# A change to a kernel

A Trainium2 kernel in raw Bass. Each change is traced through the code before it is run; then its result is given, and at the end why.

## The inputs

From the reference program:

~~~python
kernel_name = 'mk_gnn_preln_d2_gnn_r64_dba9a5'
~~~

The reference program's inputs, by name, type and shape:

~~~text
x: float32 [100000, 16]
src: int32 [50000]
dst: int32 [50000]
edge_attr_16: float32 [50000, 16]
edge_attr_8: float32 [50000, 8]
L0_gnn_W1: float32 [8, 64]
L0_gnn_b1: float32 [64]
L0_gnn_W2: float32 [64, 256]
L0_gnn_b2: float32 [256]
L0_gnn_root: float32 [16, 16]
L0_gnn_bias: float32 [16]
L0_gnn_ln_w: float32 [16]
L0_gnn_ln_b: float32 [16]
L1_gnn_W_msg: float32 [16, 256]
L1_gnn_b_msg: float32 [256]
L1_gnn_W_attn: float32 [16, 256]
L1_gnn_b_attn: float32 [256]
~~~

## The kernel

This version passes the check below. Parts that the changes do not touch are left out, as marked.

~~~python
from contextlib import ExitStack
import concourse.bass as bass
from concourse import mybir
F32 = mybir.dt.float32
I32 = mybir.dt.int32
BF16 = mybir.dt.bfloat16
ALU = mybir.AluOpType
ACT = mybir.ActivationFunctionType
X = mybir.AxisListType.X
N = 100000
E = 50000
C = 16
P = 125
T = E // P
CT = 8
CE = CT * P
NCH = T // CT
NP = N // P
NS = NP // NCH
W = C * C
HID = 64
K8 = 8
ENDS = 2 * T
EP = 100
EG = ENDS // EP
SPLITC = E // 8 // (NCH // 2)
NB = 10
NN = NP // NB
EPS = 1e-5
SKIP = float(1 << 20)
BIG = 3.0e38
LINKS1 = 20
STEPS = NCH * 4
class Chain:
    def __init__(self, sem):
        self.sem, self.count, self.loop = sem, 0, None
    def next(self):
        self.count += 1
        return self.now()
    def now(self):
        if self.loop is None:
            return self.count
        i, first, per = self.loop
        return i * per + (self.count - first * per)
    def enter(self, i, first, per):
        self.loop = (i, first, per)
        self.start = self.count
    def leave(self, times):
        per = self.loop[2]
        assert self.count - self.start == per, (self.count, self.start, per)
        self.count = self.start + times * per
        self.loop = None
def gnn_kernel(nc, x, src_cols, dst, dst_cols, ends, end_cols, ea16T, ea8T, W1, b1, W2, b2, root, bias, ln_w, ln_b,
               Wm, bm, Wa, ba, ident, fold, out):
    agg_tab = nc.dram_tensor("agg_tab", [N, C + 1], F32, kind="Internal").ap()
    ft_tab = nc.dram_tensor("ft_tab", [N, C], F32, kind="Internal").ap()
    x1_tab = nc.dram_tensor("x1_tab", [N, C], F32, kind="Internal").ap()
    stack_tab = nc.dram_tensor("stack_tab", [6 * C, E], BF16, kind="Internal").ap()
    flag_tab = nc.dram_tensor("flag_tab", [E], F32, kind="Internal").ap()
    row_tab = nc.dram_tensor("row_tab", [4, T, 2, W], F32, kind="Internal").ap()
    with ExitStack() as ctx:
        def sb(name, shape, dt=F32):
            return ctx.enter_context(nc.sbuf_tensor(name, shape, dt))
        def sem(name):
            return ctx.enter_context(nc.semaphore(name))
        def sem2(name):
            return [sem(f"{name}_even"), sem(f"{name}_odd")]
        hb = sb("hb", [P, NP * C])
        ident_sb = sb("ident_sb", [128, 128])
        fold_sb = sb("fold_sb", [128, C])
        w1_sb = sb("w1_sb", [K8, HID])
# ... lines 72 to 81 left out
        wstack = sb("wstack", [6 * C + 3, 2 * W], BF16)
        col_f = sb("col_f", [P, NCH, 2, CT])
        col_i = sb("col_i", [P, NCH, CT], I32)
        same_e = sb("same_e", [128, ENDS])
        live_e = sb("live_e", [128, ENDS])
# ... lines 87 to 89 left out
        ARENA = 27400
        arena = sb("arena", [128, ARENA])
        place = [0]
        def carve(rows, cols, dt=F32):
            words = cols if dt != BF16 else cols // 2
            a = arena[0:rows, place[0]:place[0] + words]
            place[0] += words
            assert place[0] <= ARENA, place[0]
            return a if dt == F32 else a.bitcast(dt)
# ... lines 99 to 155 left out
        base1 = place[0]
        Sm = [carve(P, CT * P).rearrange("p (t e) -> p t e", t=CT) for _ in range(2)]
        Lm = [carve(P, CT * P).rearrange("p (t e) -> p t e", t=CT) for _ in range(2)]
        En = [carve(P, 4 * W).rearrange("p (t m w) -> p t m w", t=2, m=2) for _ in range(8)]
        Mx = [carve(128, 4 * P).rearrange("p (h e) -> p h e", h=2) for _ in range(2)]
        MT = [carve(P, 2 * W).rearrange("p (t w) -> p t w", t=2) for _ in range(2)]
        dd = [carve(P, 2 * W).rearrange("p (t w) -> p t w", t=2) for _ in range(2)]
        ex = [carve(P, 2 * W).rearrange("p (t w) -> p t w", t=2) for _ in range(2)]
        lnd = [carve(P, 2 * W).rearrange("p (t w) -> p t w", t=2) for _ in range(2)]
        Rd = [carve(P, 2 * W).rearrange("p (t w) -> p t w", t=2) for _ in range(2)]
        at = carve(P, 2 * W).rearrange("p (t w) -> p t w", t=2)
        wv = [carve(P, 2 * W).rearrange("p (t w) -> p t w", t=2) for _ in range(2)]
        arow = [carve(2, 2 * W) for _ in range(2)]
        vr = [carve(P, 2 * C).rearrange("p (t c) -> p t c", t=2) for _ in range(2)]
        fts = [carve(P, CT * C).rearrange("p (t c) -> p t c", t=CT) for _ in range(2)]
        top1, place[0] = place[0] - 2 * CT * C, base1
        rows4 = [carve(EP, EG * W).rearrange("p (g w) -> p g w", g=EG) for _ in range(4)]
        bound1 = carve(128, 6 * ENDS).rearrange("p (m h e) -> p m h e", m=3, h=2)
        bm_r = carve(128, 2 * ENDS).rearrange("p (h e) -> p h e", h=2)
        bm_nf, bm_sf = (carve(128, ENDS) for _ in range(2))
        end_ft = carve(EP, EG * C).rearrange("p (g c) -> p g c", g=EG)
        end_x1 = carve(EP, EG * C).rearrange("p (g c) -> p g c", g=EG)
        fin = [carve(P, NN * C) for _ in range(3)]
        assert place[0] <= top1, (place[0], top1)
        place[0] = base1
        bm_m, bm_x, bm_c, bm_w, bm_a = (carve(128, 2 * ENDS).rearrange("p (h e) -> p h e", h=2) for _ in range(5))
        assert place[0] <= base1 + 4 * EG * W
        bank = [ctx.enter_context(nc.psum_tensor(f"bank{i}", [128, 512], F32)) for i in range(8)]
# ... lines 184 to 194 left out
        s_wstack = sem("s_wstack")
        s_dve = sem("s_dve")
        s_act = sem("s_act")
        s_cols = sem("s_cols")
# ... lines 199 to 251 left out
        l1_MTc = sem("l1_MTc")
        l1_B = sem("l1_B")
        l1_d = sem("l1_d")
        l1_ex = sem("l1_ex")
# ... lines 256 to 259 left out
        l1_w = sem("l1_w")
        l1_F = sem("l1_F")
# ... lines 262 to 265 left out
        l1_ac = sem("l1_ac")
        l1_rowd = sem2("l1_rowd")
        l1_rowl = sem2("l1_rowl")
        l1_rowa = sem2("l1_rowa")
# ... lines 270 to 273 left out
        l1_Fc = sem("l1_Fc")
        l1_put = sem2("l1_put")
# ... lines 276 to 288 left out
        def wait_pos(eng, s, value):
            if not (isinstance(value, int) and value <= 0):
                eng.wait_ge(s, value)
        def valid(i, k):
            return not isinstance(i, int) or 0 <= 8 * i + k < STEPS
        def run_slots(eng, slot, chain=None, links=0):
            turns = STEPS // 8
            for k in range(16):
                slot(k // 8, k % 8)
            with eng.Fori(2, turns - 1) as i:
                if chain:
                    chain.enter(i, 2, links)
                for k in range(8):
                    slot(i, k)
            if chain:
                chain.leave(turns - 3)
            for k in range(8):
                slot(turns - 1, k)
            for k in range(6):
                slot(turns, k)
        def both(a):
            return a.rearrange("p (t w) -> p t w", t=2)
        block = ctx.enter_context(nc.Block())
        def bcast_rows(ap, rows, cols):
            return ap.rearrange("(a n) -> a n", a=1).broadcast_to([rows, cols])
        x_part = x.rearrange("(p n) c -> p (n c)", p=P)
        @block.sync
        def _(sp):
# ... lines 317 to 343 left out
            for dst_ap, src_ap in (
                (w1_sb[:, :], W1), (b1_sb[:, :], b1.rearrange("(h a) -> h a", a=1)), (w2_sb[0:HID, :], W2),
                (w2_sb[HID:HID + 1, :], b2.rearrange("(a n) -> a n", a=1)), (lnb_sb[:, :], bcast_rows(ln_b, P, C)),
                (ident_sb[:, :], ident),
            ):
                sp.dma_start(dst_ap, src_ap).then_inc(s_const, 16)
            load(0, 1)
            with sp.Fori(1, NCH // 2) as i:
                load(i, 0)
                load(i, 1)
            sp.wait_ge(l0_put[0], 128 * (NCH // 2))
            sp.wait_ge(l0_put[1], 128 * (NCH // 2))
            sp.wait_ge(l0_end, 16 * EG)
            sp.wait_ge(l0_rootc, NCH)
            sp.wait_ge(sp_out, 96 * (NCH // 2))
            for k in range(NB + 2):
                if k < NB:
# ... lines 361 to 373 left out
            def load1(i, k):
                c, b = 2 * i + k // 4, (k % 8) // 4
                wait_pos(sp, l1_A, 8 * (c - 1))
                sp.sem_inc(l1_sp, 1)
                wait_pos(sp, l1_M, 4 * (c - 1))
                sp.sem_inc(l1_sp, 1)
                sp.dma_start(stk[b][0:6 * C, :], stack_tab[:, bass.ds(c * CE, CE)]).then_inc(l1_in[b], 16)
                sp.dma_start(flg[b], bcast_rows(flag_tab[bass.ds(c * CE, CE)], 128, CE)).then_inc(l1_in[b], 16)
                sp.dma_start(dsb[b], bcast_rows(dst[bass.ds(c * CE, CE)], P, CE)).then_inc(l1_in[b], 16)
            def load_idx(i, k):
                c, b = 2 * i + k // 4, (k % 8) // 4
                wait_pos(sp, l1_pre, c - 1)
                sp.sem_inc(l1_sp, 1)
                sp.dma_start(src1[b], src_cols[:, bass.ds(c * CT, CT)]).then_inc(l1_idx[b], 16)
            def rows_of(m, i, k):
                return row_tab[m, bass.ds(16 * i + 2 * k, 2), :, :].rearrange("t q w -> q t w")
            def slot(i, k):
                if valid(i, k - 6):
                    n, q = 8 * i + k - 6, k % 2
                    sp.wait_ge(l1_ac, n + 1)
                    sp.sem_inc(l1_sp, 1)
                    sp.dma_start(rows_of(3, i, k - 6), both(arow[q])).then_inc(l1_rowa[q], 16)
                if valid(i, k - 4):
                    n, q = 8 * i + k - 4, k % 2
                    sp.wait_ge(l1_ln, n + 1)
                    sp.sem_inc(l1_sp, 1)
                    sp.dma_start(rows_of(2, i, k - 4), lnd[q][0:P:P - 1, :, :]).then_inc(l1_rowl[q], 16)
                if valid(i, k - 2):
                    n, q = 8 * i + k - 2, k % 2
                    sp.wait_ge(l1_d, n + 1)
                    sp.sem_inc(l1_sp, 1)
                    sp.dma_start(rows_of(0, i, k - 2), En[(k - 2) % 8][0:P:P - 1, :, 1, :]).then_inc(l1_rowd[q], 16)
                    sp.dma_start(rows_of(1, i, k - 2), dd[q][0:P:P - 1, :, :]).then_inc(l1_rowd[q], 16)
                if k % 4 == 1 and valid(i, k + 3):
                    load1(i, k + 3)
                if k % 4 == 2 and valid(i, k + 6):
                    load_idx(i, k + 6)
            load_idx(0, 0)
# ... lines 412 to 414 left out
            for q in range(2):
                sp.wait_ge(l1_rowd[q], 16 * STEPS)
                sp.wait_ge(l1_rowl[q], 8 * STEPS)
                sp.wait_ge(l1_rowa[q], 8 * STEPS)
            sp.wait_ge(l1_F, STEPS)
            for m in range(4):
                sp.dma_start(rows4[m], row_tab[m, :, :, :].rearrange("t q w -> (t q) w")
                             .rearrange("(g p) w -> p g w", p=EP)).then_inc(b_in, 16)
            sp.wait_ge(l1_put[0], 128 * (NCH // 2))
            sp.wait_ge(l1_put[1], 128 * (NCH // 2))
            for k in range(NB + 2):
                if k < NB:
# ... lines 427 to 437 left out
        def _(pool):
            pool.memset(root_sb[:, :], 0.0).then_inc(s_root0, 1)
            pool.memset(zero, 0.0).then_inc(s_zero, 1)
            def gather(i, b):
                pool.wait_ge(l0_x[b], 32 * (i + 1))
                pool.sem_inc(l0_gate, 1)
                for t in range(CT):
                    pool.indirect_dma_start(out=xin[b][:, t, :], out_offset=None, in_=x,
                                            in_offset=bass.IndirectOffsetOnAxis(ap=src0[b][:, t:t + 1], axis=0)
                                            ).then_inc(l0_got[b], 16)
            def scatter(i, b):
                pool.wait_ge(s_zeroed, 128)
                pool.wait_ge(l0_segc, 2 * i + b + 1)
                pool.wait_ge(l0_sc, 2 * i + b + 1)
                pool.sem_inc(l0_gate, 1)
                for t in range(CT):
                    pool.indirect_dma_start(out=agg_tab, out_offset=bass.IndirectOffsetOnAxis(ap=sc0[b][:, t:t + 1], axis=0),
                                            in_=segs[b][:, t, :], in_offset=None,
                                            bounds_check=N - 1, oob_is_err=False).then_inc(l0_put[b], 16)
            gather(0, 0)
            gather(0, 1)
            with pool.Fori(1, NCH // 2) as i:
                gather(i, 0)
                scatter(i - 1, 0)
                gather(i, 1)
                scatter(i - 1, 1)
            scatter(NCH // 2 - 1, 0)
            scatter(NCH // 2 - 1, 1)
            pool.wait_ge(l0_runc, 1)
            for g in range(EG):
                pool.indirect_dma_start(out=agg_tab, out_offset=bass.IndirectOffsetOnAxis(ap=idx_e[:, g:g + 1], axis=0),
                                        in_=end_seg[:, g, :], in_offset=None,
                                        bounds_check=N - 1, oob_is_err=False).then_inc(l0_end, 16)
            def weigh(k):
                r = nt[k % 3]
                pool.wait_ge(n_y, k + 1)
                pool.tensor_tensor(r, r, lnw_sb[:, :].rearrange("p (a c) -> p a c", a=1).broadcast_to([P, NN, C]),
                                   ALU.mult).then_inc(n_w, 1)
                pool.wait_ge(n_w, k + 1)
                pool.tensor_tensor(r, r, hb[:, k * NN * C:(k + 1) * NN * C].rearrange("p (n c) -> p n c", c=C),
                                   ALU.add).then_inc(n_z, 1)
            def residual(k):
                pool.wait_ge(n_silu, k + 1)
                pool.wait_ge(n_xin[k % 2], 16 * (k // 2 + 1))
                pool.tensor_tensor(hb[:, k * NN * C:(k + 1) * NN * C], ns[k % 2],
                                   xn[k % 2].rearrange("p n c -> p (n c)"), ALU.add).then_inc(n_x1, 1)
# ... lines 484 to 489 left out
            pool.wait_ge(n_out, 16 * NB)
            def gather1(i, d):
                b = d % 2
                pool.wait_ge(l1_idx[b], 16 * (i + d // 2 + 1))
                wait_pos(pool, l1_pre, 2 * i + d - 1)
                pool.sem_inc(l1_gate, 1)
                for t in range(CT):
                    pool.indirect_dma_start(out=rows1[b][:, t, :], out_offset=None, in_=x1_tab,
                                            in_offset=bass.IndirectOffsetOnAxis(ap=src1[b][:, t:t + 1], axis=0)
                                            ).then_inc(l1_got[b], 16)
            def scatter1(i, d):
                b = d % 2
                pool.wait_ge(l1_Fc, 2 * i + d + 1)
                pool.wait_ge(l1_sc, 2 * i + d + 1)
                pool.sem_inc(l1_gate, 1)
                for t in range(CT):
                    pool.indirect_dma_start(out=ft_tab, out_offset=bass.IndirectOffsetOnAxis(ap=sc1[b][:, t:t + 1], axis=0),
                                            in_=fts[b][:, t, :], in_offset=None,
                                            bounds_check=N - 1, oob_is_err=False).then_inc(l1_put[b], 16)
            for c in range(4):
                gather1(0, c)
            with pool.Fori(1, NCH // 2 - 1) as i:
                gather1(i, 2)
                scatter1(i, -2)
                gather1(i, 3)
                scatter1(i, -1)
            for c in range(NCH - 4, NCH):
                scatter1(0, c)
            pool.wait_ge(l1_F, STEPS)
            for g in range(EG):
                pool.indirect_dma_start(out=end_x1[:, g, :], out_offset=None, in_=x1_tab,
                                        in_offset=bass.IndirectOffsetOnAxis(ap=idx_x[:, g:g + 1], axis=0)
                                        ).then_inc(b_x1, 16)
            for k in range(NB):
                pool.wait_ge(f_in[k % 3], 16 * (k // 3 + 1))
                pool.tensor_tensor(fin[k % 3], fin[k % 3], hb[:, k * NN * C:(k + 1) * NN * C], ALU.add
                                   ).then_inc(f_sum, 1)
            for k in range(3):
                pool.wait_ge(f_out[k], 16 * len(range(k, NB, 3)))
            pool.wait_ge(b_fc, 1)
            for g in range(EG):
                pool.indirect_dma_start(out=out, out_offset=bass.IndirectOffsetOnAxis(ap=idx_e[:, g:g + 1], axis=0),
                                        in_=end_ft[:, g, :], in_offset=None,
                                        bounds_check=N - 1, oob_is_err=False).then_inc(b_put, 16)
        @block.tensor
        def _(pe):
            pe.wait_ge(s_const, 16 * 6)
            pe.wait_ge(s_ones, 1)
            def weights(i, b, s):
                c = 2 * i + b
                if not (isinstance(i, int) and i == 0 and b == 0 and s < 2):
                    pe.wait_ge(l0_prod, 4 * c + s - 1)
                for k in range(2):
                    t = 2 * s + k
                    ins = pe.matmul(bank[s % 2][0:P, k * W:(k + 1) * W], hid[b][:, t * P:(t + 1) * P], w2_sb[:, :],
                                    start=True, stop=True)
                ins.then_inc(l0_w, 1)
            def hidden(i, d):
                b, c = d % 2, 2 * i + d
                pe.wait_ge(l0_in[b], 32 * (i + d // 2 + 1))
                wait_pos(pe, l0_h, c)
                for k in range(2):
                    ins = pe.matmul(bank[2 + k][0:HID, 0:CE // 2], w1_sb[:, :], ea8[b][:, k * CE // 2:(k + 1) * CE // 2],
                                    start=True, stop=True)
                ins.then_inc(l0_z, 1)
            def chunk(i, b, last=False):
                c = 2 * i + b
                pe.wait_ge(l0_h, c + 1)
                if b == 0 and isinstance(i, int) and i == 0:
                    pe.wait_ge(s_rootok, 1)
                for s in range(3):
# ... lines 561 to 563 left out
                for g in range(2):
                    ins = pe.transpose(bank[4][:, g * 128:g * 128 + P],
                                       hx[:, CT + 8 * g:CT + 8 * g + 8, :].rearrange("p t c -> p (t c)"),
                                       ident_sb[0:P, 0:P])
                ins.then_inc(l0_ht, 1)
                weights(i, b, 3)
# ... lines 570 to 572 left out
                wait_pos(pe, l0_rootc, c)
                if b == 0 and isinstance(i, int) and i == 0:
                    pe.wait_ge(s_rootok, 3)
                for g in range(2):
                    pe.matmul(bank[5][0:P, g * 128:(g + 1) * 128], hT[:, g, :], root_sb[:, :], start=True, stop=False)
                    ins = pe.matmul(bank[5][0:P, g * 128:(g + 1) * 128], ones_row[:, :], bias_row[:, :],
                                    start=False, stop=True)
# ... lines 580 to 591 left out
            with pe.Fori(1, NCH // 2 - 1) as i:
                chunk(i, 0)
                chunk(i, 1)
            chunk(NCH // 2 - 1, 0)
            chunk(NCH // 2 - 1, 1, last=True)
            pe.wait_ge(l0_run, 1)
            for g in range(EG):
                ins = pe.transpose(bank[6][0:EP, g * (C + 1):(g + 1) * (C + 1)], bound0[:, g * EP:(g + 1) * EP],
                                   ident_sb[0:C + 1, 0:C + 1])
            ins.then_inc(l0_runT, 1)
            pe.wait_ge(s_wstack, 16 * 9)
            pe.wait_ge(l1_ones, 1)
            pe.wait_ge(l0_runc, 1)
            def edge_weights(i, k, t):
                b, s = (k % 8) // 4, k % 4
                n = 8 * i + k
                if s == 0 and t == 0:
                    if isinstance(i, int):
                        pe.wait_ge(l1_in[b], 48 * (n // 8 + 1))
                    else:
                        pe.wait_ge(l1_in[b], 48 * (i + k // 8 + 1))
                wait_pos(pe, l1_e, 2 * n + t - 1)
                pe.matmul(bank[t][0:P, :], stk[b][:, (2 * s + t) * P:(2 * s + t + 1) * P], wstack[:, :],
                          start=True, stop=True).then_inc(l1_A, 1)
            def slot(i, k):
                if valid(i, k):
                    edge_weights(i, k, 0)
                if valid(i, k - 2):
                    n, q = 8 * i + k - 2, k % 2
                    pe.wait_ge(l1_M, n + 1)
                    wait_pos(pe, l1_MTc, n)
                    for t in range(2):
                        for h in range(2):
                            ins = pe.transpose(bank[3][0:P, (2 * t + h) * 128:(2 * t + h + 1) * 128],
                                               Mx[q][:, h, t * P:(t + 1) * P], ident_sb[:, :])
                    ins.then_inc(l1_MT, 1)
                if valid(i, k):
                    edge_weights(i, k, 1)
                if valid(i, k - 1):
                    n = 8 * i + k - 1
                    pe.wait_ge(l1_e, 2 * n + 2)
                    wait_pos(pe, l1_M, n)
                    for t in range(2):
                        for h in range(2):
                            ins = pe.transpose(bank[2][:, (2 * h + t) * P:(2 * h + t + 1) * P],
                                               En[(k - 1) % 8][:, t, 1, h * 128:(h + 1) * 128], ident_sb[0:P, 0:P])
                    ins.then_inc(l1_T, 1)
                if valid(i, k - 4):
                    n, q, b, s = 8 * i + k - 4, k % 2, ((k - 4) % 8) // 4, k % 4
                    pe.wait_ge(l1_ex, n + 1)
                    wait_pos(pe, l1_ln, n)
                    for t in range(2):
                        ins = pe.matmul(bank[5][0:P, t * W:(t + 1) * W], Sm[b][:, 2 * s + t, :], ex[q][:, t, :],
                                        start=True, stop=True)
                    ins.then_inc(l1_D, 1)
                if valid(i, k - 2):
                    n, q, b, s = 8 * i + k - 2, k % 2, ((k - 2) % 8) // 4, (k - 2) % 4
                    pe.wait_ge(l1_MTc, n + 1)
                    wait_pos(pe, l1_d, n)
                    pe.wait_ge(l1_L, n + 1)
                    for t in range(2):
                        ins = pe.matmul(bank[4][0:P, t * W:(t + 1) * W], Lm[b][:, 2 * s + t, :], MT[q][:, t, :],
                                        start=True, stop=True)
                    ins.then_inc(l1_B, 1)
                if valid(i, k - 5):
                    n, q, b, s = 8 * i + k - 5, (k - 5) % 2, ((k - 5) % 8) // 4, (k - 5) % 4
                    pe.wait_ge(l1_w, n + 1)
                    wait_pos(pe, l1_ac, n)
                    if s == 0:
                        wait_pos(pe, l1_Fc, 2 * i + (k - 5) // 4)
                    for t in range(2):
                        tt = 2 * s + t
                        pe.matmul(bank[6][0:P, b * 128 + tt * C:b * 128 + (tt + 1) * C], Sm[b][:, tt, :], vr[q][:, t, :],
                                  start=True, stop=True)
                        ins = pe.matmul(bank[7][0:2, t * W:(t + 1) * W], Sm[b][:, tt, 0:P:P - 1], wv[q][:, t, :],
                                        start=True, stop=True)
                    ins.then_inc(l1_F, 1)
            run_slots(pe, slot)
            pe.wait_ge(b_row, 2)
            pe.wait_ge(l1_Fc, NCH)
            for j in range(12):
                m, h, r = j // 4, j // 2 % 2, j % 2
                if j >= 8:
                    pe.wait_ge(b_Tc, j - 7)
                for g in range(4):
                    ins = pe.transpose(bank[j % 8][:, g * EP:(g + 1) * EP],
                                       rows4[(0, 2, 3)[m]][:, 4 * r + g, h * 128:(h + 1) * 128], ident_sb[0:EP, 0:EP])
                ins.then_inc(b_T, 1)
            pe.wait_ge(b_q, 1)
            for g in range(EG):
                for h in range(2):
                    ins = pe.matmul(bank[0][0:EP, g * C:(g + 1) * C], bm_a[:, h, g * EP:(g + 1) * EP], fold_sb[:, :],
# ... lines 684 to 686 left out
        def _(act):
            def clear(tab, w, zeroed):
                eighth = NP * w // 8
                for k in range(8):
                    act.dma_start(tab.rearrange("(p n) c -> p (n c)", p=P)[:, k * eighth:(k + 1) * eighth],
                                  zero[:, 0:eighth]).then_inc(zeroed, 16)
# ... lines 693 to 710 left out
            def hidden(i, d):
                b, c = d % 2, 2 * i + d
                act.wait_ge(l0_z, c + 1)
                wait_pos(act, l0_w, 4 * (c - 1))
                for k in range(2):
                    ins = nc.scalar.activation(hid[b][0:HID, k * CE // 2:(k + 1) * CE // 2],
                                               bank[2 + k][0:HID, 0:CE // 2], ACT.Silu, bias=b1_sb[:, 0:1])
                ins.then_inc(l0_h, 1)
            def chunk(i, b, last=False):
                c = 2 * i + b
                act.wait_ge(l0_ht, c + 1)
                wait_pos(act, l0_root, c)
                nc.scalar.activation(hT, bank[4][:, 0:256].rearrange("p (g e) -> p g e", g=2)[:, :, 0:P],
                                     ACT.Copy).then_inc(l0_htc, 1)
                if not last:
                    hidden(i, b + 1)
                act.wait_ge(l0_root, c + 1)
                nc.scalar.activation(rr[:, bass.ds(c * NS * C, NS * C)], bank[5][0:P, 0:NS * C],
                                     ACT.Copy).then_inc(l0_rootc, 1)
                act.wait_ge(l0_seg, c + 1)
                if not (isinstance(i, int) and i == 0):
                    act.wait_ge(l0_put[b], 128 * i)
                nc.scalar.activation(bound0[:, bass.ds(c * 2 * CT, 2 * CT)], bank[7][0:C + 1, 0:2 * CT], ACT.Copy)
                nc.scalar.activation(segs[b].rearrange("p t c -> p (t c)"), bank[6][0:P, 0:CT * (C + 1)],
                                     ACT.Copy).then_inc(l0_segc, 1)
                if b == 1:
                    act.wait_ge(sp_done, i + 1)
# ... lines 738 to 747 left out
            for k in range(3):
                act.dma_start(wstack[6 * C + k:6 * C + k + 1, :], wpart[C:C + 1, k, :]).then_inc(s_wstack, 16)
            with act.Fori(1, NCH // 2 - 1) as i:
                chunk(i, 0)
                chunk(i, 1)
            chunk(NCH // 2 - 1, 0)
            chunk(NCH // 2 - 1, 1, last=True)
            act.wait_ge(l0_runT, 1)
            nc.scalar.activation(end_seg.rearrange("p g c -> p (g c)"), bank[6][0:EP, 0:EG * (C + 1)],
                                 ACT.Copy).then_inc(l0_runc, 1)
            for k in range(NB + 1):
                if k < NB:
# ... lines 760 to 777 left out
            def rows_squared(i, d):
                act.wait_ge(l1_c, 2 * i + d + 1)
                wait_pos(act, l1_v, 2 * i + d)
                nc.scalar.activation(sq1, rows1[d % 2], ACT.Square).then_inc(l1_q, 1)
            def rows_rstd(i, d):
                c = 2 * i + d
                act.wait_ge(l1_v, c + 1)
                wait_pos(act, l1_pre, c)
                nc.scalar.activation(st1[:, 2, :], st1[:, 1, :], ACT.Ln).then_inc(s_act, 1)
                act.wait_ge(s_act, c + 1)
                nc.scalar.activation(st1[:, 2, :], st1[:, 2, :], ACT.Exp, scale=-0.5).then_inc(l1_y, 1)
            rows_squared(0, 0)
            rows_rstd(0, 0)
            def slot(i, k):
                if k == 0:
                    act.preload_act_table_set("natural_log_exp_and_others")
                if valid(i, k - 2):
                    n, q = 8 * i + k - 2, k % 2
                    act.wait_ge(l1_MT, n + 1)
                    wait_pos(act, l1_B, n - 1)
                    nc.scalar.activation(MT[q], both(bank[3][0:P, :]), ACT.Copy).then_inc(l1_MTc, 1)
                if valid(i, k - 6):
                    n, q = 8 * i + k - 6, (k - 6) % 2
                    act.wait_ge(l1_F, n + 1)
                    wait_pos(act, l1_rowa[q], 8 * (n - (k - 6) % 2))
                    nc.scalar.activation(arow[q], bank[7][0:2, :], ACT.Copy).then_inc(l1_ac, 1)
                    if (k - 6) % 4 == 3:
                        b, c = ((k - 6) % 8) // 4, 2 * i + (k - 6) // 4
                        wait_pos(act, l1_put[b], 128 * (i + (k - 6) // 8))
                        nc.scalar.activation(fts[b].rearrange("p t c -> p (t c)"), bank[6][0:P, b * 128:(b + 1) * 128],
                                             ACT.Copy).then_inc(l1_Fc, 1)
                if valid(i, k - 1):
                    n, b, s = 8 * i + k - 1, ((k - 1) % 8) // 4, (k - 1) % 4
                    act.wait_ge(l1_S, 2 * i + (k - 1) // 4 + 1)
                    wait_pos(act, l1_B, n - 7)
                    for t in range(2 * s, 2 * s + 2):
                        ins = nc.scalar.activation(Lm[b][:, t, :], Sm[b][:, t, :], ACT.Copy,
                                                   scale=dc1[b][:, 1, t:t + 1])
                    ins.then_inc(l1_L, 1)
                if valid(i, k - 4):
                    n, q = 8 * i + k - 4, k % 2
                    act.wait_ge(l1_D, n + 1)
                    wait_pos(act, l1_rowl[q], 8 * (n - k % 2))
                    wait_pos(act, l1_at, n - 1)
                    nc.scalar.activation(lnd[q], both(bank[5][0:P, :]), ACT.Ln).then_inc(l1_ln, 1)
                    act.wait_ge(l1_ln, n + 1)
                    nc.scalar.activation(Rd[q], lnd[q], ACT.Exp, scale=-1.0).then_inc(l1_R, 1)
                if valid(i, k - 2):
                    n, q = 8 * i + k - 2, k % 2
                    act.wait_ge(l1_d, n + 1)
                    wait_pos(act, l1_at, n - 1)
                    nc.scalar.activation(ex[q], dd[q], ACT.Exp).then_inc(l1_ex, 1)
                if k % 4 == 1 and valid(i, k + 3):
                    rows_squared(i, k // 4 + 1)
                if k % 4 == 2 and valid(i, k + 2):
                    rows_rstd(i, k // 4 + 1)
            run_slots(act, slot)
            act.wait_ge(b_in, 64)
            nc.scalar.activation(rows4[2], rows4[2], ACT.Exp).then_inc(b_row, 1)
            for j in range(12):
                m, h, r = j // 4, j // 2 % 2, j % 2
                act.wait_ge(b_T, j + 1)
                nc.scalar.activation(bound1[:, m, h, r * 4 * EP:(r + 1) * 4 * EP], bank[j % 8][:, 0:4 * EP],
                                     ACT.Copy).then_inc(b_Tc, 1)
            act.wait_ge(b_d, 1)
            nc.scalar.activation(bm_c[:, :, :], bm_c[:, :, :], ACT.Exp).then_inc(b_x, 1)
            nc.scalar.activation(bm_w[:, :, :], bm_w[:, :, :], ACT.Exp).then_inc(b_x, 1)
            for h in range(2):
                act.wait_ge(b_s, h + 1)
                nc.scalar.activation(bm_r[:, h, :], bm_x[:, h, :], ACT.Ln).then_inc(b_ln, 1)
                act.wait_ge(b_ln, h + 1)
                nc.scalar.activation(bm_r[:, h, :], bm_r[:, h, :], ACT.Exp, scale=-1.0).then_inc(b_r, 1)
        @block.vector
        def _(dve):
            ch = Chain(s_dve)
            V = nc.vector
            def link(ins):
                ins.then_inc(s_dve, 1)
                dve.wait_ge(s_dve, ch.next())
            def rstd(y, v, t, total):
                link(V.tensor_scalar(v, total, 1.0 / C, EPS, ALU.mult, ALU.add))
                link(V.tensor_scalar(y.bitcast(I32), v.bitcast(I32), -0.5, 1597463007.0, ALU.mult, ALU.add))
                for _ in range(3):
                    link(V.scalar_tensor_tensor(t, y, -0.5, v, ALU.mult, ALU.mult))
                    link(V.tensor_tensor(t, t, y, ALU.mult))
                    link(V.scalar_tensor_tensor(y, t, 1.5, y, ALU.add, ALU.mult))
            def mark(ins):
                ins.then_inc(s_dve, 1)
                return ch.next()
            def wide(a, rows):
                return a.rearrange("p (n a) -> p n a", a=1).broadcast_to([P, rows, C])
# ... lines 869 to 902 left out
            def centre(a, rows, groups, nth):
                m = cen[0:rows, 0:groups]
                a3 = a.rearrange("p (g o) -> p g o", o=C)
                link(V.tensor_reduce(m, a3, X, ALU.add))
                V.scalar_tensor_tensor(a3, m.rearrange("p (g a) -> p g a", a=1).broadcast_to([rows, groups, C]),
                                       -1.0 / C, a3, ALU.mult, ALU.add).then_inc(s_rootok, 1)
                dve.wait_ge(s_rootok, nth)
# ... lines 910 to 914 left out
            R = CT + NS
            def layernorm(xi):
                tot, v, y, t = (st[:, k, :] for k in range(4))
                link(V.tensor_reduce(tot, xi, X, ALU.add))
                link(V.scalar_tensor_tensor(xi, wide(tot, R), -1.0 / C, xi, ALU.mult, ALU.add))
                link(V.tensor_tensor(sq, xi, xi, ALU.mult))
                link(V.tensor_reduce(tot, sq, X, ALU.add))
                rstd(y, v, t, tot)
                return y
# ... lines 924 to 976 left out
            ch.leave(NCH // 2 - 1)
            dve.wait_ge(l0_segc, NCH)
            link(V.tensor_tensor(bound0[:, :], bound0[:, :], live_e[0:C + 1, :], ALU.mult))
            V.tensor_tensor_scan(bound0[:, :], same_e[0:C + 1, :], bound0[:, :], 0.0, ALU.mult, ALU.add
                                 ).then_inc(l0_run, 1)
            cnt, rc, tot, v, y, t = (nst[:, j, :] for j in range(6))
            def mean_and_root(k):
                a, r = ag[k % 2], nt[k % 3]
                dve.wait_ge(n_in[k % 2], 16 * (k // 2 + 1))
                link(V.tensor_scalar(cnt, a[:, :, C:C + 1].rearrange("p n a -> p (n a)"), 1.0, None, ALU.max))
                link(V.reciprocal(rc, cnt))
                if k >= 3:
                    dve.wait_ge(n_silu, k - 2)
                link(V.tensor_tensor(r, a[:, :, 0:C], wide(rc, NN), ALU.mult))
                V.tensor_tensor(r, r, rr[:, k * NN * C:(k + 1) * NN * C].rearrange("p (n c) -> p n c", c=C),
                                ALU.add).then_inc(n_row, 1)
            def normalise(k):
                dve.wait_ge(n_sq, k + 1)
                link(V.tensor_reduce(tot, nq, X, ALU.add))
                rstd(y, v, t, tot)
                V.tensor_tensor(nt[k % 3], nt[k % 3], wide(y, NN), ALU.mult).then_inc(n_y, 1)
                dve.wait_ge(n_y, k + 1)
# ... lines 999 to 1008 left out
            def rows_sum(i, d):
                dve.wait_ge(l1_got[d % 2], 128 * (i + d // 2 + 1))
                return mark(V.tensor_reduce(tot1, rows1[d % 2], X, ALU.add))
            def rows_centred(i, d, after):
                xi = rows1[d % 2]
                dve.wait_ge(s_dve, after)
                V.scalar_tensor_tensor(xi, wide(tot1, CT), -1.0 / C, xi, ALU.mult, ALU.add).then_inc(l1_c, 1)
            def rows_squares(i, d):
                dve.wait_ge(l1_q, 2 * i + d + 1)
                return mark(V.tensor_reduce(tot1, sq1, X, ALU.add))
            def rows_variance(i, d, after):
                dve.wait_ge(s_dve, after)
                V.tensor_scalar(v1, tot1, 1.0 / C, EPS, ALU.mult, ALU.add).then_inc(l1_v, 1)
            def newton_a(i, d):
                dve.wait_ge(l1_y, 2 * i + d + 1)
                return mark(V.scalar_tensor_tensor(t1, y1, -0.5, v1, ALU.mult, ALU.mult))
            def newton_b(after):
                dve.wait_ge(s_dve, after)
                return mark(V.tensor_tensor(t1, t1, y1, ALU.mult))
            def newton_c(after):
                dve.wait_ge(s_dve, after)
                return mark(V.scalar_tensor_tensor(u1, t1, 1.5, y1, ALU.add, ALU.mult))
            def rows_relu(i, d, after):
                c, b = 2 * i + d, d % 2
                dve.wait_ge(s_dve, after)
                V.scalar_tensor_tensor(h1[b], rows1[b], 0.0, wide(u1, CT), ALU.max, ALU.mult).then_inc(l1_pre, 1)
                wait_pos(dve, l1_L, 4 * (c - 1))
                link(V.tensor_copy(dc1[b], col_f[:, bass.ds(c, 1), :, :].rearrange("p a k t -> p (a k) t")))
            def same_segment(i, b):
                c = 2 * i + b
                wait_pos(dve, l1_F, 4 * (c - 1))
                V.tensor_tensor(Sm[b], dsb[b].rearrange("p (t e) -> p t e", e=P),
                                dc1[b][:, 0, :].rearrange("p (t a) -> p t a", a=1).broadcast_to([P, CT, P]),
                                ALU.is_equal).then_inc(l1_S, 1)
            def slot(i, k):
                if valid(i, k):
                    n, b, s = 8 * i + k, k // 4, k % 4
                    wait_pos(dve, l1_rowd[k % 2], 16 * (n - 6 - k % 2))
                    if k % 4 == 0:
                        dve.wait_ge(l1_pre, 2 * i + b + 1)
                for t in range(2):
                    if valid(i, k):
                        dve.wait_ge(l1_A, 2 * n + t + 1)
                        V.tensor_tensor(En[k % 8][:, t, :, :].rearrange("p m (i o) -> p m i o", o=C),
                                        bank[t][0:P, :].rearrange("p (m i o) -> p m i o", m=2, o=C),
                                        h1[b][:, 2 * s + t, :].rearrange("p (m i o) -> p m i o", m=1, o=1)
                                        .broadcast_to([P, 2, C, C]), ALU.mult).then_inc(l1_e, 1)
                    n5, q5 = 8 * i + k - 5, (k - 5) % 2
                    if t == 0 and valid(i, k - 5):
                        dve.wait_ge(l1_at, n5 + 1)
                        wait_pos(dve, l1_F, n5 - 1)
                        weighted = mark(V.tensor_tensor(wv[q5], at, En[(k - 5) % 8][:, :, 0, :], ALU.mult))
                    if t == 1 and valid(i, k - 5):
                        dve.wait_ge(s_dve, weighted)
                        V.tensor_reduce(vr[q5], wv[q5].rearrange("p t (i o) -> p t o i", i=C), X, ALU.add
                                        ).then_inc(l1_w, 1)
                if k % 4 == 1 and valid(i, k - 9):
                    c, b = 2 * i + (k - 9) // 4, ((k - 9) % 8) // 4
                    wait_pos(dve, l1_put[b], 128 * (i + (k - 9) // 8))
                    V.tensor_copy(sc1[b], col_i[:, bass.ds(c, 1), :].rearrange("p a t -> p (a t)")).then_inc(l1_sc, 1)
                ln, d = valid(i, k - k % 4 + 4), k // 4 + 1
                if ln and k % 4 == 1:
                    m = rows_sum(i, d)
                if ln and k % 4 == 2:
                    m = rows_squares(i, d)
                if ln and k % 4 == 3:
                    m = newton_a(i, d)
                if valid(i, k - 1):
                    n, b, s, q = 8 * i + k - 1, ((k - 1) % 8) // 4, (k - 1) % 4, (k - 1) % 2
                    dve.wait_ge(l1_T, n + 1)
                    wait_pos(dve, l1_MT, n - 1)
                    for h in range(2):
                        ins = V.tensor_tensor_scan(Mx[q][:, h, :], flg[b][:, 2 * s * P:(2 * s + 2) * P],
                                                   bank[2][:, h * 2 * P:(h + 1) * 2 * P], 0.0, ALU.min, ALU.max)
                    ins.then_inc(l1_M, 1)
                if ln and k % 4 == 1:
                    rows_centred(i, d, m)
                if ln and k % 4 == 2:
                    rows_variance(i, d, m)
                if ln and k % 4 == 3:
                    m = newton_b(m)
                if valid(i, k - 2):
                    n, q = 8 * i + k - 2, k % 2
                    dve.wait_ge(l1_B, n + 1)
                    wait_pos(dve, l1_ex, n - 1)
                    wait_pos(dve, l1_rowd[q], 16 * (n - k % 2))
                    V.tensor_tensor(dd[q], En[(k - 2) % 8][:, :, 1, :], both(bank[4][0:P, :]),
                                    ALU.subtract).then_inc(l1_d, 1)
                if ln and k % 4 == 3:
                    m = newton_c(m)
                if valid(i, k - 4):
                    n, q = 8 * i + k - 4, k % 2
                    dve.wait_ge(l1_R, n + 1)
                    V.tensor_tensor(at, ex[q], Rd[q], ALU.mult).then_inc(l1_at, 1)
                if ln and k % 4 == 3:
                    rows_relu(i, d, m)
                if valid(i, k) and k % 4 == 0:
                    same_segment(i, k // 4)
            m = rows_sum(0, 0)
            rows_centred(0, 0, m)
            m = rows_squares(0, 0)
            rows_variance(0, 0, m)
            m = newton_a(0, 0)
            m = newton_b(m)
            m = newton_c(m)
            rows_relu(0, 0, m)
            run_slots(dve, slot, ch, LINKS1)
            dve.wait_ge(b_in, 64)
            V.tensor_tensor(rows4[0], rows4[0], rows4[1], ALU.subtract).then_inc(b_row, 1)
            V.tensor_scalar(bm_nf, live_e[:, :], 2.0, -1.0, ALU.mult, ALU.add)
            link(V.tensor_scalar(bm_sf, same_e[:, :], 2.0, -1.0, ALU.mult, ALU.add))
# ... lines 1120 to 1123 left out
            for h in range(2):
                link(V.tensor_tensor(bm_m[:, h, :], bound1[:, 0, h, :], bm_nf, ALU.min))
                link(V.tensor_tensor_scan(bm_x[:, h, :], bm_sf, bm_m[:, h, :], 0.0, ALU.min, ALU.max))
                link(V.tensor_tensor(bm_c[:, h, 1:], bm_x[:, h, :-1], bm_x[:, h, 1:], ALU.subtract))
                link(V.tensor_scalar(bm_c[:, h, :], bm_c[:, h, :], 0.0, None, ALU.min))
                ins = V.tensor_tensor(bm_w[:, h, :], bm_m[:, h, :], bm_x[:, h, :], ALU.subtract)
            ins.then_inc(b_d, 1)
            dve.wait_ge(b_x, 2)
# ... lines 1132 to 1146 left out
_OUTS = [((N, C), 'float32')]
def kernel(**inputs):
# ... lines 1149 to 1151 left out
    from concourse.bass_utils import run_bass_kernel_spmd as _run
    nc = _bacc.Bacc("TRN2", target_bir_lowering=False, num_devices=1)
    a = {k: _np.asarray(v) for k, v in inputs.items()}
    dst_tiles = a["dst"].reshape(T, P)
    ends = _np.concatenate([dst_tiles[:, [0, P - 1]].reshape(-1), _np.full(1, -1, a["dst"].dtype)])
    sent = {
# ... lines 1158 to 1165 left out
        "fold": _np.tile(_np.eye(C, dtype=_np.float32), (8, 1)),
    }
    arrays, args = {}, []
    for name, value in sent.items():
        value = _np.ascontiguousarray(value)
        arrays[f"in_{name}_dram"] = value
        args.append(nc.dram_tensor(f"in_{name}_dram", value.shape, _mybir.dt.from_np(value.dtype),
                                   kind="ExternalInput").ap())
    for i, (shape, dtype) in enumerate(_OUTS):
        args.append(nc.dram_tensor(f"out_{i}_dram", shape, _mybir.dt.from_np(_np.dtype(dtype)),
# ... lines 1176 to 1180 left out
~~~

## The check

Each version is built for the chip and then run in the instruction-level simulator with its race detector on. The run must end, and the outputs must be finite and agree with the reference within bounds. A version can fail by a data race, a semaphore race, a deadlock, NaN or inf, wrong values, a read of memory that it has not written, or a refusal by the build. The simulator fills memory that was never written with NaN and refuses most reads of bytes that still belong to an earlier tile.

## Change 1, to the kernel above

~~~diff
--- before.py
+++ after.py
@@ -29,7 +29,7 @@
 EPS = 1e-5
 SKIP = float(1 << 20)
 BIG = 3.0e38
-LINKS1 = 20
+LINKS1 = 12
 STEPS = NCH * 4
 class Chain:
     def __init__(self, sem):
@@ -165,8 +165,7 @@
         Rd = [carve(P, 2 * W).rearrange("p (t w) -> p t w", t=2) for _ in range(2)]
         at = carve(P, 2 * W).rearrange("p (t w) -> p t w", t=2)
         wv = [carve(P, 2 * W).rearrange("p (t w) -> p t w", t=2) for _ in range(2)]
-        arow = [carve(2, 2 * W) for _ in range(2)]
-        vr = [carve(P, 2 * C).rearrange("p (t c) -> p t c", t=2) for _ in range(2)]
+        arow = [carve(P, 2 * W) for _ in range(2)]
         fts = [carve(P, CT * C).rearrange("p (t c) -> p t c", t=CT) for _ in range(2)]
         top1, place[0] = place[0] - 2 * CT * C, base1
         rows4 = [carve(EP, EG * W).rearrange("p (g w) -> p g w", g=EG) for _ in range(4)]
@@ -392,7 +391,7 @@
                     n, q = 8 * i + k - 6, k % 2
                     sp.wait_ge(l1_ac, n + 1)
                     sp.sem_inc(l1_sp, 1)
-                    sp.dma_start(rows_of(3, i, k - 6), both(arow[q])).then_inc(l1_rowa[q], 16)
+                    sp.dma_start(rows_of(3, i, k - 6), both(arow[q][0:P:P - 1, :])).then_inc(l1_rowa[q], 16)
                 if valid(i, k - 4):
                     n, q = 8 * i + k - 4, k % 2
                     sp.wait_ge(l1_ln, n + 1)
@@ -499,7 +498,7 @@
                                             ).then_inc(l1_got[b], 16)
             def scatter1(i, d):
                 b = d % 2
-                pool.wait_ge(l1_Fc, 2 * i + d + 1)
+                pool.wait_ge(l1_Fc, 8 * i + 4 * d + 4)
                 pool.wait_ge(l1_sc, 2 * i + d + 1)
                 pool.sem_inc(l1_gate, 1)
                 for t in range(CT):
@@ -516,6 +515,10 @@
             for c in range(NCH - 4, NCH):
                 scatter1(0, c)
             pool.wait_ge(l1_F, STEPS)
+            for q in range(2):
+                pool.wait_ge(l1_rowd[q], 16 * STEPS)
+                pool.wait_ge(l1_rowl[q], 8 * STEPS)
+                pool.wait_ge(l1_rowa[q], 8 * STEPS)
             for g in range(EG):
                 pool.indirect_dma_start(out=end_x1[:, g, :], out_offset=None, in_=x1_tab,
                                         in_offset=bass.IndirectOffsetOnAxis(ap=idx_x[:, g:g + 1], axis=0)
@@ -647,28 +650,27 @@
                 if valid(i, k - 2):
                     n, q, b, s = 8 * i + k - 2, k % 2, ((k - 2) % 8) // 4, (k - 2) % 4
                     pe.wait_ge(l1_MTc, n + 1)
+                    wait_pos(pe, l1_ex, n)
                     wait_pos(pe, l1_d, n)
                     pe.wait_ge(l1_L, n + 1)
                     for t in range(2):
-                        ins = pe.matmul(bank[4][0:P, t * W:(t + 1) * W], Lm[b][:, 2 * s + t, :], MT[q][:, t, :],
-                                        start=True, stop=True)
+                        pe.matmul(bank[4][0:P, t * W:(t + 1) * W], Lm[b][:, 2 * s + t, :], MT[q][:, t, :],
+                                  start=True, stop=False)
+                        ins = pe.matmul(bank[4][0:P, t * W:(t + 1) * W], ident_sb[0:P, 0:P], En[(k - 2) % 8][:, t, 1, :],
+                                        start=False, stop=True)
                     ins.then_inc(l1_B, 1)
                 if valid(i, k - 5):
                     n, q, b, s = 8 * i + k - 5, (k - 5) % 2, ((k - 5) % 8) // 4, (k - 5) % 4
                     pe.wait_ge(l1_w, n + 1)
-                    wait_pos(pe, l1_ac, n)
-                    if s == 0:
-                        wait_pos(pe, l1_Fc, 2 * i + (k - 5) // 4)
+                    wait_pos(pe, l1_ac, n - 1)
+                    wait_pos(pe, l1_Fc, n - 1)
                     for t in range(2):
-                        tt = 2 * s + t
-                        pe.matmul(bank[6][0:P, b * 128 + tt * C:b * 128 + (tt + 1) * C], Sm[b][:, tt, :], vr[q][:, t, :],
-                                  start=True, stop=True)
-                        ins = pe.matmul(bank[7][0:2, t * W:(t + 1) * W], Sm[b][:, tt, 0:P:P - 1], wv[q][:, t, :],
+                        ins = pe.matmul(bank[6 + q][0:P, t * W:(t + 1) * W], Sm[b][:, 2 * s + t, :], wv[q][:, t, :],
                                         start=True, stop=True)
                     ins.then_inc(l1_F, 1)
             run_slots(pe, slot)
             pe.wait_ge(b_row, 2)
-            pe.wait_ge(l1_Fc, NCH)
+            pe.wait_ge(l1_Fc, STEPS)
             for j in range(12):
                 m, h, r = j // 4, j // 2 % 2, j % 2
                 if j >= 8:
@@ -795,17 +797,12 @@
                     n, q = 8 * i + k - 2, k % 2
                     act.wait_ge(l1_MT, n + 1)
                     wait_pos(act, l1_B, n - 1)
-                    nc.scalar.activation(MT[q], both(bank[3][0:P, :]), ACT.Copy).then_inc(l1_MTc, 1)
+                    nc.scalar.activation(MT[q], both(bank[3][0:P, :]), ACT.Copy, scale=-1.0).then_inc(l1_MTc, 1)
                 if valid(i, k - 6):
                     n, q = 8 * i + k - 6, (k - 6) % 2
                     act.wait_ge(l1_F, n + 1)
                     wait_pos(act, l1_rowa[q], 8 * (n - (k - 6) % 2))
-                    nc.scalar.activation(arow[q], bank[7][0:2, :], ACT.Copy).then_inc(l1_ac, 1)
-                    if (k - 6) % 4 == 3:
-                        b, c = ((k - 6) % 8) // 4, 2 * i + (k - 6) // 4
-                        wait_pos(act, l1_put[b], 128 * (i + (k - 6) // 8))
-                        nc.scalar.activation(fts[b].rearrange("p t c -> p (t c)"), bank[6][0:P, b * 128:(b + 1) * 128],
-                                             ACT.Copy).then_inc(l1_Fc, 1)
+                    nc.scalar.activation(arow[q], bank[6 + q][0:P, :], ACT.Copy).then_inc(l1_ac, 1)
                 if valid(i, k - 1):
                     n, b, s = 8 * i + k - 1, ((k - 1) % 8) // 4, (k - 1) % 4
                     act.wait_ge(l1_S, 2 * i + (k - 1) // 4 + 1)
@@ -824,9 +821,11 @@
                     nc.scalar.activation(Rd[q], lnd[q], ACT.Exp, scale=-1.0).then_inc(l1_R, 1)
                 if valid(i, k - 2):
                     n, q = 8 * i + k - 2, k % 2
-                    act.wait_ge(l1_d, n + 1)
+                    act.wait_ge(l1_B, n + 1)
                     wait_pos(act, l1_at, n - 1)
-                    nc.scalar.activation(ex[q], dd[q], ACT.Exp).then_inc(l1_ex, 1)
+                    nc.scalar.activation(ex[q], both(bank[4][0:P, :]), ACT.Exp).then_inc(l1_ex, 1)
+                    wait_pos(act, l1_rowd[q], 16 * (n - k % 2))
+                    nc.scalar.activation(dd[q], both(bank[4][0:P, :]), ACT.Copy).then_inc(l1_d, 1)
                 if k % 4 == 1 and valid(i, k + 3):
                     rows_squared(i, k // 4 + 1)
                 if k % 4 == 2 and valid(i, k + 2):
@@ -1057,11 +1056,15 @@
                     if t == 0 and valid(i, k - 5):
                         dve.wait_ge(l1_at, n5 + 1)
                         wait_pos(dve, l1_F, n5 - 1)
-                        weighted = mark(V.tensor_tensor(wv[q5], at, En[(k - 5) % 8][:, :, 0, :], ALU.mult))
-                    if t == 1 and valid(i, k - 5):
-                        dve.wait_ge(s_dve, weighted)
-                        V.tensor_reduce(vr[q5], wv[q5].rearrange("p t (i o) -> p t o i", i=C), X, ALU.add
-                                        ).then_inc(l1_w, 1)
+                        V.tensor_tensor(wv[q5], at, En[(k - 5) % 8][:, :, 0, :], ALU.mult).then_inc(l1_w, 1)
+                if valid(i, k - 6):
+                    n, b, s, q = 8 * i + k - 6, ((k - 6) % 8) // 4, (k - 6) % 4, k % 2
+                    dve.wait_ge(l1_F, n + 1)
+                    if s == 0:
+                        wait_pos(dve, l1_put[b], 128 * (i + (k - 6) // 8))
+                    V.tensor_reduce(fts[b][:, 2 * s:2 * s + 2, :],
+                                    bank[6 + q][0:P, :].rearrange("p (t i o) -> p t o i", t=2, i=C), X, ALU.add
+                                    ).then_inc(l1_Fc, 1)
                 if k % 4 == 1 and valid(i, k - 9):
                     c, b = 2 * i + (k - 9) // 4, ((k - 9) % 8) // 4
                     wait_pos(dve, l1_put[b], 128 * (i + (k - 9) // 8))
@@ -1087,18 +1090,12 @@
                     rows_variance(i, d, m)
                 if ln and k % 4 == 3:
                     m = newton_b(m)
-                if valid(i, k - 2):
-                    n, q = 8 * i + k - 2, k % 2
-                    dve.wait_ge(l1_B, n + 1)
-                    wait_pos(dve, l1_ex, n - 1)
-                    wait_pos(dve, l1_rowd[q], 16 * (n - k % 2))
-                    V.tensor_tensor(dd[q], En[(k - 2) % 8][:, :, 1, :], both(bank[4][0:P, :]),
-                                    ALU.subtract).then_inc(l1_d, 1)
                 if ln and k % 4 == 3:
                     m = newton_c(m)
                 if valid(i, k - 4):
                     n, q = 8 * i + k - 4, k % 2
                     dve.wait_ge(l1_R, n + 1)
+                    wait_pos(dve, l1_w, n)
                     V.tensor_tensor(at, ex[q], Rd[q], ALU.mult).then_inc(l1_at, 1)
                 if ln and k % 4 == 3:
                     rows_relu(i, d, m)
~~~

### Trace

1. The diff, hunk by hunk.
   - `LINKS1` goes from 20 to 12.
   - `arow` grows from 2 rows to P rows; `vr` goes, so `fts` and `top1` move down.
   - The SP row DMA 3 reads `arow[q][0:P:P - 1, :]`.
   - `scatter1` counts `l1_Fc` per step; Pool gains row waits before `end_x1`.
   - PE B adds an identity matmul of `En` in bank 4. PE F writes bank `6 + q` from `wv`. The tail wait is `l1_Fc >= STEPS`.
   - ACT negates `MT`, copies `arow` from bank `6 + q`, no longer writes `fts`, and reads bank 4 for `ex` and `dd`.
   - DVE drops `vr` and `dd`, and reduces bank `6 + q` into `fts`; `at` gains a wait on `l1_w`.

2. Chain count. The old body had 8 `weighted` marks plus, per chunk, rows_sum, rows_squares, newton_a, b, c and the link in rows_relu: 8 + 2·6 = 20. Without the marks it is 12, so the assertion in `leave` holds.

3. Space. Both forms of `arow` take 2·512 words, since `carve` counts columns. From `base1`: Sm and Lm 4000, En 8192, Mx 1000, the five pairs 5120, at 512, wv 1024, arow 1024. That puts `top1` at 20872. The tail layout is 8192 + 4800 + 1600 + 1600 + 256 + 3840 = 20288, which fits.

4. Does the tail reuse live bytes? `end_x1` is at 16320–16448, inside `lnd[0]` (16264–16776). Pool now waits `l1_rowl[q]` for 8·200 = 1600, which is 100 steps of 16, and `l1_rowd` for 3200, which is 100 steps of 32. `fin[2]` (19008–20288) reaches into `arow[0]`, and SP waits `l1_rowa` earlier. The printed waits order these; part of the fin code is left out.

5. Arithmetic. Bank 4 receives Lm·(−MT) with start=True, then I·En with start=False. The t=1 start clears bank bits only after t=0 has finished its pair, so the zero-region rule loses nothing. The result is En − max, the old `dd`. The reduction over i now follows the segment matmul, and the two sums commute. Rows 0 and 124 of the full product equal the former two-column product. The shapes of `rows_of(3)` and the source are both 2×2×256.

6. Bank 4 hazards. B(n) waits `l1_ex >= n` and `l1_d >= n`, so both ACT reads of n−1 are finished. ACT's two reads sit on one engine behind `l1_B >= n+1`. For n=0 the waits vanish; for n=199 they need 199 of each. `dd[q]` is rewritten after `16 * (n - k % 2)`: at n=10, q=0 that is 160, or five even steps (0 to 8) of 32. Closed.

7. `En` lifetime. The identity matmul reads `En[(k - 2) % 8]` after PE has seen `l1_e >= 2n+2` for that step in T. DVE overwrites the slot eight steps later behind `l1_rowd`, whose DMA follows `l1_d`, which follows `l1_B`. Closed.

8. Other reuse. `at` is rewritten behind `wait_pos(dve, l1_w, n)`, covering its last reader. `wv[q5]` waits F(n5−2) by `l1_F >= n5-1`. `ex[q]` waits at(n−2), which follows R, ln and D(n−2).

9. `fts` and the scatter. Fc(n) runs in slot n+6, and chunk c ends at 4c+4, matching `8 * i + 4 * d + 4`; at i=1, d=−2 that is 4. `fts[b]` is refilled at s == 0 behind `128 * (i + (k - 6) // 8)`. In slot i, k=2 this is chunk 2i−1 with i−1 earlier chunks in that buffer, which is right. The last step, 199, falls in slot 205, inside the final `range(6)`.

10. Can the waits cycle? In slot s, DVE needs F(s−6) from PE slot s−1. That F needs w(s−6) from DVE slot s−1 and ac and Fc of s−8. ACT's ex(s−2) needs B(s−2) in PE slot s, which needs MTc(s−2), earlier on ACT, and ex and d of s−3. ACT also needs at(s−4), late in DVE slot s, which needs R(s−4), earlier on ACT. Put(c−2) is needed in slot 4c+6, while its Fc and `l1_sc` come in slot 4c+1. No cycle appears.

11. PE against the readers of banks 6 and 7. F(n) writes bank `6 + n%2` and waits `l1_ac >= n-1` and `l1_Fc >= n-1`, so both reads of n−2 are complete. The double buffer is right: at n=2 it needs one of each, at n=199 it needs 198.

12. Are the two readers ordered with each other? ACT runs `act.wait_ge(l1_F, n + 1)`, a `l1_rowa` wait for older DMAs, then `nc.scalar.activation(arow[q], bank[6 + q][0:P, :], ACT.Copy)`. DVE runs `dve.wait_ge(l1_F, n + 1)`, an older `l1_put` wait at s == 0, then `V.tensor_reduce(...)` over `bank[6 + q][0:P, :]`. Take n=0 in slot 6. Both take bank 6, partitions 0–124, all 512 columns, released by the same increment. Fc does not wait for `l1_ac`(n), and ac does not wait for `l1_Fc`(n).

13. Could an indirect chain separate them? DVE before Fc(s−6) has A(s,1), at(s−5) and older values. ACT before ac(s−6) has MT(s−2), and MT(s−2) follows M(s−2) of DVE slot s−1. Neither follows the other's read of the same step. At n=100 in slot 106 the picture is the same, with bank 6 read by both. In the old code ACT alone read banks 6 and 7 in this loop.

14. Is a read beside a read a hazard? The Trainium skill's PSUM page says any two of TensorE, ScalarE and VectorE on one bank and quadrant collide, ScalarE read with VectorE read included. It raises PSUM_COLLISION and mostly gives the readers wrong data. Here all four quadrants are shared, so this is an unordered PSUM bank conflict.

15. Ranking. Space, counts, arithmetic and progress close. The one fault found is the pair of unordered reads of bank `6 + q` by ScalarE and VectorE, possible from step 0 and repeated for 200 steps. The forecast is a bank-conflict data race. The doubt is whether the detector treats two reads of one bank as a conflict; the values themselves would otherwise be right.

Verdict before the run: it fails with a data race (chance of passing: 41 in 100).

### Result

The version failed with a data race.

~~~text
PsumBankConflict: PSUM bank conflict (core 0): Activation READ(bank6) and the earlier DVE READ(bank6) both use PSUM bank 6, partitions 0-31, and nothing orders them: the earlier instruction is DVE instruction #1791 and engine Activation is only synchronized with DVE instructions through #1787.
Prior Instruction I-5214 : DVE TensorReduce wait:S[l1_F]>=1 out=[dt.float32@arena_set+26616:[[27400, 125], [1, 32]]] in=[dt.float32@bank6_set:[[512, 125], [256, 2], [1, 16], [16, 16]]] op=AluOpType.add axis=AxisListType.X  update:S[l1_Fc]++1
Current Instruction I-3518 : ACT Activation wait:S[l1_F]>=1 out=[dt.float32@arena_set+25592:[[27400, 125], [1, 512]]] in=[dt.float32@bank6_set:[[512, 125], [1, 512]], 0, 1, 0] func=ActivationFunctionType.Copy  update:S[l1_ac]++1
~~~

## Trying a fix

Step 12 found it: ACT's `arow` copy and DVE #1791's reduction into `fts` both start at `l1_F >= 1` and read bank 6; ACT knows DVE only through #1787. One reader must wait for the other. ACT can wait on the existing `l1_Fc`, for both banks.

~~~diff
--- before.py
+++ after.py
@@ -803,4 +803,5 @@
                     act.wait_ge(l1_F, n + 1)
                     wait_pos(act, l1_rowa[q], 8 * (n - (k - 6) % 2))
+                    act.wait_ge(l1_Fc, n + 1)
                     nc.scalar.activation(arow[q], bank[6 + q][0:P, :], ACT.Copy).then_inc(l1_ac, 1)
                 if valid(i, k - 1):
~~~

`l1_Fc >= n + 1` puts the copy of step n after its reduction, for either bank. The new risk is a cycle: ACT slot s now needs DVE's reduction of s-6. That reduction needs A(s,1), at(s-5) and F(s-6), which rest on ACT work through slot s-1 only; its `l1_put` belongs to an older chunk. No count or space changes. A fault hidden later in the run is the remaining doubt, so a pass is likely. Chance of passing: 85 in 100.

The patched version passed the check.

The run bears out the cause and the patch: the bank conflict is gone and no second fault showed, though nothing was run on a chip. The patch cures the fault. It gives up the chance that ACT's copy and DVE's reduction of one step overlap, and keeps the whole change. PE's `wait_pos(pe, l1_Fc, n - 1)` is now implied by its `l1_ac` wait and stays as a harmless spare. The printed loop shows no other place to mend.

## Why change 1 failed

The deciding rule is from the Trainium skill's PSUM page: no two of TensorE, ScalarE and VectorE may use one bank and quadrant at the same time, two reads included. Before the change one engine, ScalarE, made all the loop's reads of banks 6 and 7. A chip can be harmed: the page measured ScalarE-read with VectorE-read as PSUM_COLLISION, with mostly wrong data. That this kernel's two reads overlap in time was not run.

The trace in hindsight. The forecast of a bank-conflict race was right, at 41 in 100 for passing. Steps 12 and 13 decided it and hold: M(s−2) in DVE slot s−1 comes after Fc(s−7) but before Fc(s−6). Step 13 leaves out a later link: ex(s−3) in ACT slot s−1 waits for at(s−5), late in DVE slot s−1, which is still before Fc(s−6). In the other direction, DVE before Fc(s−6) rests on ACT only through slot s−1, so no indirect order exists. The result settles step 15's doubt: the detector counts two unordered reads of one bank. Step 11 holds too, but it orders only the matmul against its readers. Step 4 rested partly on left-out fin code; the patched version passed with that layout unchanged.

To carry over. When a change gives a PSUM bank a second reader on another engine in the same 32-partition quadrant, check that the two readers are ordered with each other: both waiting on the matmul's increment, and the matmul waiting on both, leaves read against read open.
